# A change to a kernel

A Trainium2 kernel in raw Bass. Each change is traced through the code before it is run; then its result is given, and at the end why.

## The inputs

From the reference program:

~~~python
kernel_name = 'mk_adaln_ffn_d1_seqx_r2_9ae607'
~~~

The reference program's inputs, by name, type and shape:

~~~text
x: float32 [64, 128, 512]
itok_B_0_2: int32 [64]
L0_cond_W1: float32 [512, 128]
L0_cond_b1: float32 [128]
L0_cond_v: float32 [128]
L0_ffn_sim_matrix: float32 [512, 8]
L0_ffn_gates: float32 [8]
L0_ffn_q_proj: float32 [8, 512, 128]
L0_ffn_k_proj: float32 [8, 512, 128]
L0_ffn_v_proj: float32 [8, 512, 128]
L0_ffn_o_proj: float32 [8, 128, 512]
~~~

## The kernel

This version passes the check below. Parts that the changes do not touch are left out, as marked.

~~~python
import concourse.bass as bass
from concourse import mybir
from contextlib import ExitStack
class Tile:
    RING = 6
    def __init__(self, lap, c):
        self.lap, self.c = lap, c
    def back(self, d):
        return Tile(self.lap, self.c - d)
    @property
    def n(self):
        return self.lap * self.RING + self.c
    def slot(self, ring):
        return self.c % ring
    def turn(self, ring):
        return self.lap * (self.RING // ring) + self.c // ring
def routed_ffn_kernel(nc: bass.Bass, x, itok, W1, b1, v, sim, gates, wq, wk, wv, wo, out):
    fp32, fp16, i32 = mybir.dt.float32, mybir.dt.float16, mybir.dt.int32
    ALU = mybir.AluOpType
    ACT = mybir.ActivationFunctionType
    AX = mybir.AxisListType
    B, S, C = x.shape
    P = 128
    A = W1.shape[1]
    E = sim.shape[1]
    D = wq.shape[2]
    NC = C // P
    D3 = 3 * D
    assert S == P and A == P and D == P
    EPS = 1e-12
    NEG = -1e30
    OFF = 1e9
    SX = 16.0
    SW = 64.0
    SA = 64.0
    ISQ = float(D) ** -0.5
    LAGS = (0, 1, 2, 3, 4, 5)
    LAG_M, LAG_A, LAG_O = LAGS[2], LAGS[4], LAGS[5]
    LOOP_FROM = LAG_O + (B - LAG_O) % Tile.RING
    LAPS = (B - LOOP_FROM) // Tile.RING
    XR = Tile.RING
    ctx = ExitStack()
    with ctx:
        def sb(name, shape, dt=fp32):
            return ctx.enter_context(nc.sbuf_tensor(name, shape, dt))
        def pb(name, shape, dt=fp32):
            return ctx.enter_context(nc.psum_tensor(name, shape, dt))
        def sem(name):
            return ctx.enter_context(nc.semaphore(name))
        ident = sb("ident", [P, P])
        ident16 = sb("ident16", [P, P], fp16)
        ones = sb("ones", [P, P])
        after_j = sb("after_j", [P, S])
        before_j = sb("before_j", [P, S])
# ... lines 55 to 60 left out
        NT = 5
# ... lines 62 to 71 left out
        sim_norm = sb("sim_norm", [P, E])
        sim_hi = sb("sim_hi", [P, NC, E], fp16)
        sim_lo = sb("sim_lo", [P, NC, E], fp16)
        halves = sb("halves", [P, E])
        bit_e = sb("bit_e", [P, E])
        ones16 = sb("ones16", [P, P], fp16)
        zeros16 = sb("zeros16", [P, C], fp16)
        sig = sb("sig", [P, E])
        WR = 2
        w_raw = sb("w_raw", [P, WR, NC * D3])
        wo_raw = sb("wo_raw", [P, WR, C])
        w_hi = sb("w_hi", [P, E, NC, D3], fp16)
        w_lo = sb("w_lo", [P, E, NC, D3], fp16)
        wo_hi = sb("wo_hi", [P, E, C], fp16)
        wo_lo = sb("wo_lo", [P, E, C], fp16)
        x_sb = sb("x_sb", [P, XR, C])
        kind = sb("kind", [P, XR, NT])
        bias = sb("bias", [P, 2, S])
        bias_tmp = sb("bias_tmp", [P, S])
# ... lines 91 to 95 left out
        p1 = sb("p1", [P, S])
        sum1 = sb("sum1", [P, 2])
        p1T = sb("p1T", [P, S])
        PR = 3
        pool_hl = sb("pool_hl", [P, PR, 2, NC * S], fp16)
        pool_sq = sb("pool_sq", [P, NC, S])
        lg = sb("lg", [P, E + 1])
        norm = sb("norm", [P, 4])
        logit = sb("logit", [P, E])
        diff = sb("diff", [P, E, E])
        beats = sb("beats", [P, E, E])
        rank = sb("rank", [P, E])
        top2 = sb("top2", [P, E])
# ... lines 109 to 114 left out
        rw = sb("rw", [P, E])
        route = sb("route", [P, XR, 3, E], fp16)
        active = sb("active", [P, E])
        active_bits = sb("active_bits", [P, XR], i32)
        mask_wide = sb("mask_wide", [P, E, S], fp16)
        pooled_e = sb("pooled_e", [P, 2, E, 2, NC * S], fp16)
# ... lines 121 to 131 left out
        y_sb = sb("y_sb", [P, 2, C])
        ps_tall = pb("ps_tall", [P, NC, S])
        ps_front = pb("ps_front", [P, 512])
        ps_attn = pb("ps_attn", [P, 512])
        ps_qkv = [pb(f"ps_qkv{i}", [P, 512]) for i in range(2)]
        ps_out = pb("ps_out", [P, C])
        ps_wide = pb("ps_wide", [P, 2, 512])
        small_in = sem("small_in")
        w_in = [sem(f"w_in{i}") for i in range(WR)]
        consts_ready = sem("consts_ready")
        pool_setup = sem("pool_setup")
# ... lines 143 to 152 left out
        w_split = sem("w_split")
        x_in = [sem(f"x_in{i}") for i in range(XR)]
        y_stored = [sem(f"y_stored{i}") for i in range(2)]
        pool_steps = sem("pool_steps")
# ... lines 157 to 167 left out
        p1_ready = sem("p1_ready")
        p1T_ready = sem("p1T_ready")
        p1T_copied = sem("p1T_copied")
        pool_ready = sem("pool_ready")
        pool_hi_ready = sem("pool_hi_ready")
        pool_sq_ready = sem("pool_sq_ready")
        pool_split = sem("pool_split")
        lg_ready = sem("lg_ready")
        lg_copied = sem("lg_copied")
        route_steps = sem("route_steps")
        bit_steps = sem("bit_steps")
        masked_ready = sem("masked_ready")
        rexp_done = sem("rexp_done")
# ... lines 181 to 206 left out
        SMALL_DMAS = 6
        def after(eng, semaphore, value):
            if not isinstance(value, int) or value > 0:
                eng.wait_ge(semaphore, value)
        def stages(lap, c, peeled):
            tiles = [Tile(lap, c - lag) for lag in LAGS]
            return [None if peeled and not 0 <= t.n < B else t for t in tiles]
        def slots(eng, one_slot, laps=LAPS):
            for c in range(LOOP_FROM):
                one_slot(*stages(0, c, True))
            with eng.Fori(0, laps) as lap:
                for u in range(Tile.RING):
                    one_slot(*stages(lap, LOOP_FROM + u, False))
            for c in range(LOOP_FROM, B + LAG_O - laps * Tile.RING):
                one_slot(*stages(laps, c, True))
        block = ctx.enter_context(nc.Block())
        @block.sync
        def _(sp):
            sp.dma_start(W1_raw[:], W1.rearrange("(c p) a -> p c a", p=P)).then_inc(small_in, 16)
            sp.dma_start(x_sb[:, 0, :], x[0, :, :]).then_inc(x_in[0], 16)
            sp.dma_start(sim_sb[:], sim.rearrange("(c p) e -> p c e", p=P)).then_inc(small_in, 16)
            sp.dma_start(b1_sb[:], b1.rearrange("(a o) -> a o", o=1)).then_inc(small_in, 16)
            sp.dma_start(v_sb[:], v.rearrange("(a o) -> a o", o=1)).then_inc(small_in, 16)
            sp.dma_start(itok_sb[:], itok.rearrange("(o b) -> o b", o=1).broadcast_to([P, B])).then_inc(small_in, 16)
            sp.dma_start(sig[:], gates.rearrange("(o e) -> o e", o=1).broadcast_to([P, E])).then_inc(small_in, 16)
            for e in range(E):
                after(sp, w_split, e - WR + 1)
                raw = w_raw[:, e % WR, :].rearrange("p (c t d) -> p c t d", c=NC, t=3)
                for t, w in enumerate((wq, wk, wv)):
                    sp.dma_start(raw[:, :, t, :], w[e, :, :].rearrange("(c p) d -> p c d", p=P))\
                      .then_inc(w_in[e % WR], 16)
                sp.dma_start(wo_raw[:, e % WR, :], wo[e, :, :]).then_inc(w_in[e % WR], 16)
            def slot(F, R, M, Q, A_, O):
                if O is not None:
                    sp.wait_ge(y_ready, O.n + 1)
                    sp.dma_start(out[bass.ds(O.n, 1), :, :].rearrange("o s c -> (o s) c"),
                                 y_sb[:, O.slot(2), :]).then_inc(y_stored[O.slot(2)], 16)
                if F is None or (isinstance(F.n, int) and F.n + 1 == B):
                    return
                ahead = F.back(-1)
                sp.dma_start(x_sb[:, ahead.slot(XR), :],
                             x[bass.ds(ahead.n, 1), :, :].rearrange("o s c -> (o s) c"))\
                  .then_inc(x_in[ahead.slot(XR)], 16)
            slots(sp, slot, LAPS - 1)
            for par in range(2):
                sp.wait_ge(y_stored[par], 16 * (B // 2))
        @block.gpsimd
        def _(pool):
            steps = [0]
            def link(ins):
                steps[0] += 1
                ins.then_inc(pool_setup, 1)
                pool.wait_ge(pool_setup, steps[0])
            link(pool.memset(ident[:], 0.0))
            link(pool.affine_select(out=ident[:], in_=ident[:], compare_op=ALU.not_equal, fill=1.0, base=0,
                                    pattern=[[-1, P]], channel_multiplier=1))
            link(pool.tensor_copy(ident16[:], ident[:]))
            link(pool.memset(ones[:], 1.0))
            link(pool.memset(after_j[:], 0.0))
            link(pool.memset(before_j[:], 0.0))
            link(pool.memset(at_j[:], 0.0))
            link(pool.affine_select(out=after_j[:], in_=after_j[:], compare_op=ALU.is_ge, fill=NEG, base=0,
                                    pattern=[[-1, S]], channel_multiplier=1))
            link(pool.affine_select(out=before_j[:], in_=before_j[:], compare_op=ALU.is_ge, fill=NEG, base=0,
                                    pattern=[[1, S]], channel_multiplier=-1))
            link(pool.affine_select(out=at_j[:], in_=at_j[:], compare_op=ALU.not_equal, fill=NEG, base=0,
                                    pattern=[[-1, S]], channel_multiplier=1))
            link(pool.memset(tie[:], 0.0))
            link(pool.affine_select(out=tie[:], in_=tie[:], compare_op=ALU.is_ge, fill=-1e-37, base=0,
                                    pattern=[[-1, E], [1, E]], channel_multiplier=0))
            link(pool.memset(half[:], 0.5))
            link(pool.memset(halves[:], 0.5))
            for e in range(E):
                last = pool.memset(bit_e[:, e:e + 1], float(2 ** e))
            link(last)
            link(pool.memset(ones16[:], 1.0))
            link(pool.memset(zeros16[:], 0.0))
            pool.iota(j_int[:], pattern=[[0, 1]], base=0, channel_multiplier=1).then_inc(consts_ready, 1)
            pool.wait_ge(sim_ss_copied, 1)
            pool.tensor_tensor(out=sim_norm[:], in0=sim_norm[:], in1=halves[:], op=ALU.pow).then_inc(sim_norm_ready, 1)
            pool.wait_ge(kinds_ready, 1)
            BIAS_STEPS = 5
            def slot(F, R, M, Q, A_, O):
                if R is not None:
                    pool.wait_ge(lg_copied, R.n + 1)
                    pool.tensor_tensor(out=norm[:, 0:1], in0=lg[:, E:E + 1], in1=half[:], op=ALU.pow)\
                        .then_inc(norm_ready, 1)
                if F is None:
                    return
                kcol = kind[:, F.slot(XR), :]
                count = [0]
                def link(ins):
                    count[0] += 1
                    ins.then_inc(pool_steps, 1)
                    pool.wait_ge(pool_steps, F.n * BIAS_STEPS + count[0])
                after(pool, qkv_copied, F.n + 1 - XR)
                link(pool.tensor_copy(kcol, kinds[:, bass.ds(F.n, 1), :].rearrange("p o t -> p (o t)")))
                after(pool, max1_ready, F.n - 1)
                b = bias[:, F.slot(2), :]
                link(pool.tensor_tensor(out=b, in0=after_j[:], in1=kcol[:, 0:1].broadcast_to([P, S]), op=ALU.mult))
                link(pool.tensor_tensor(out=bias_tmp[:], in0=before_j[:], in1=kcol[:, 1:2].broadcast_to([P, S]), op=ALU.mult))
                link(pool.tensor_tensor(out=b, in0=b, in1=bias_tmp[:], op=ALU.add))
                link(pool.tensor_tensor(out=bias_tmp[:], in0=at_j[:], in1=kcol[:, 2:3].broadcast_to([P, S]), op=ALU.mult))
                pool.tensor_tensor(out=b, in0=b, in1=bias_tmp[:], op=ALU.add).then_inc(bias_ready, 1)
                assert count[0] == BIAS_STEPS
            slots(pool, slot)
        @block.scalar
        def _(act):
            act.wait_ge(small_in, 16 * SMALL_DMAS)
            act.activation(W1_hi[:], W1_raw[:], ACT.Copy, scale=SW).then_inc(W1_hi_ready, 1)
            act.activation(sig[:], sig[:], ACT.Exp, scale=-1.0).then_inc(gate_exp_ready, 1)
            for e in range(E):
                act.wait_ge(w_in[e % WR], 64 * (e // WR + 1))
                act.activation(w_hi[:, e, :, :].rearrange("p c n -> p (c n)"), w_raw[:, e % WR, :], ACT.Copy,
                               scale=SW)
                act.activation(wo_hi[:, e, :], wo_raw[:, e % WR, :], ACT.Copy, scale=SW).then_inc(w_hi_ready, 1)
            act.wait_ge(setup_done, 1)
            def slot(F, R, M, Q, A_, O):
                if F is not None:
                    act.wait_ge(xT_ready, F.n + 1)
                    act.activation(xT_hi[:], ps_tall[:], ACT.Copy, scale=SX).then_inc(xT_hi_ready, 1)
                if M is not None:
                    act.wait_ge(mask_ready, M.n + 1)
                    after(act, pooled_e_ready, M.n * E)
                    act.activation(mask_wide[:].rearrange("p e s -> p (e s)"),
                                   ps_wide[:].rearrange("p h n -> p (h n)"), ACT.Copy).then_inc(mask_copied, 1)
                if F is not None:
                    act.wait_ge(h_ready, F.n + 1)
                    act.activation(h_sb[:], ps_front[:, 0:S], ACT.Tanh, bias=b1_sb[:], scale=1.0 / (SX * SW))\
                        .then_inc(tanh_done, 1)
                if A_ is not None:
                    act.wait_ge(qkT_ready, A_.n + 1)
                    act.activation(qkT[:].rearrange("p t s -> p (t s)"), ps_attn[:, 0:2 * S], ACT.Copy)\
                        .then_inc(qkT_copied, 1)
                if F is not None:
                    act.wait_ge(max1_ready, F.n + 1)
                    act.activation(p1[:], s1[:], ACT.Exp, bias=m1[:], accum_out=sum1[:, 0:1])\
                        .then_inc(exp1_done, 1)
                if A_ is not None:
                    act.wait_ge(max2_ready, A_.n + 1)
                    act.activation(p2[:], s2[:], ACT.Exp, bias=m2[:], accum_out=sum2[:, 0:1])\
                        .then_inc(exp2_done, 1)
                if F is not None:
                    act.wait_ge(p1T_ready, F.n + 1)
                    act.activation(p1T[:], ps_front[:, 0:S], ACT.Copy).then_inc(p1T_copied, 1)
                if A_ is not None:
                    act.wait_ge(p2T_ready, A_.n + 1)
                    act.activation(p2T[:], ps_attn[:, 0:S], ACT.Copy).then_inc(p2T_copied, 1)
                if F is not None:
                    act.wait_ge(pool_ready, F.n + 1)
                    after(act, pooled_e_ready, (F.n + 1 - PR) * E)
                    act.activation(pool_hl[:, F.slot(PR), 0, :], ps_tall[:].rearrange("p c s -> p (c s)"), ACT.Copy,
                                   scale=SX).then_inc(pool_hi_ready, 1)
                    act.activation(pool_sq[:], ps_tall[:], ACT.Square).then_inc(pool_sq_ready, 1)
                if A_ is not None:
                    act.wait_ge(ao_ready, A_.n + 1)
                    act.activation(aoT[:], ps_attn[:, 0:S], ACT.Copy).then_inc(ao_copied, 1)
                    act.wait_ge(ao_e_ready, A_.n + 1)
                    act.activation(ao_hi[:, A_.slot(2), :, :], ao_e[:], ACT.Copy).then_inc(ao_hi_ready, 1)
                if R is not None:
                    act.wait_ge(masked_ready, R.n + 1)
                    act.activation(rexp[:], masked[:], ACT.Exp, bias=best[:, 2:3], accum_out=rsum[:, 0:1])\
                        .then_inc(rexp_done, 1)
                if Q is not None:
                    act.wait_ge(qkv_ready, Q.n + 1)
                    act.activation(qkv[:], ps_qkv[Q.slot(2)][:, 0:D3], ACT.Identity, scale=kind[:, Q.slot(XR), 4:5])\
                        .then_inc(qkv_copied, 1)
            slots(act, slot)
        @block.vector
        def _(dve):
            steps = [0]
            def link(ins):
                steps[0] += 1
                ins.then_inc(dve_setup, 1)
                dve.wait_ge(dve_setup, steps[0])
# ... lines 382 to 384 left out
            dve.scalar_tensor_tensor(out=W1_lo[:], in0=W1_raw[:], scalar=SW, in1=W1_hi[:], op0=ALU.mult,
                                     op1=ALU.subtract)
            dve.wait_ge(consts_ready, 1)
            dve.tensor_scalar(v_wide[:], ones[:], v_sb[:], None, ALU.mult)
            link(dve.tensor_copy(counts[:, 0:1], j_int[:]))
            link(dve.tensor_scalar(counts[:, 1:2], counts[:, 0:1], -1.0, float(S), ALU.mult, ALU.add))
# ... lines 391 to 405 left out
            dve.wait_ge(sim_ss_ready, 1)
            dve.tensor_copy(sim_norm[:], ps_front[:, 0:E]).then_inc(sim_ss_copied, 1)
            dve.wait_ge(sim_norm_ready, 1)
            link(dve.tensor_scalar(sim_norm[:], sim_norm[:], EPS, None, ALU.max))
            link(dve.reciprocal(sim_norm[:], sim_norm[:]))
            for c in range(NC):
                last = dve.tensor_tensor(out=sim_sb[:, c, :], in0=sim_sb[:, c, :], in1=sim_norm[:], op=ALU.mult)
            link(last)
            link(dve.tensor_scalar(sim_sb[:], sim_sb[:], SW, None, ALU.mult))
            link(dve.tensor_copy(sim_hi[:], sim_sb[:]))
            link(dve.tensor_tensor(out=sim_lo[:], in0=sim_sb[:], in1=sim_hi[:], op=ALU.subtract))
            dve.wait_ge(gate_exp_ready, 1)
            link(dve.tensor_scalar(sig[:], sig[:], 1.0, None, ALU.add))
            dve.reciprocal(sig[:], sig[:]).then_inc(setup_done, 1)
            dve.wait_ge(setup_done, 1)
            for e in range(E):
                dve.wait_ge(w_hi_ready, e + 1)
                dve.scalar_tensor_tensor(out=w_lo[:, e, :, :].rearrange("p c n -> p (c n)"),
                                         in0=w_raw[:, e % WR, :], scalar=SW,
                                         in1=w_hi[:, e, :, :].rearrange("p c n -> p (c n)"),
                                         op0=ALU.mult, op1=ALU.subtract)
                dve.scalar_tensor_tensor(out=wo_lo[:, e, :], in0=wo_raw[:, e % WR, :], scalar=SW,
                                         in1=wo_hi[:, e, :], op0=ALU.mult, op1=ALU.subtract).then_inc(w_split, 1)
            FRONT_STEPS, ATTN_STEPS, BIT_STEPS, ROUTE_STEPS = 2, 2, 1, 12
            class Steps:
                def __init__(self, semaphore, tile, per_tile):
                    self.semaphore, self.tile, self.per_tile, self.count = semaphore, tile, per_tile, 0
                def mark(self, ins):
                    self.count += 1
                    assert self.count <= self.per_tile
                    ins.then_inc(self.semaphore, 1)
                def wait(self):
                    dve.wait_ge(self.semaphore, self.tile.n * self.per_tile + self.count)
            def mask_experts(M, first, end):
                if M is None:
                    return
                for e in range(first, end):
                    if e == 0:
                        dve.wait_ge(mask_copied, M.n + 1)
                        after(dve, qkv_ready, M.n - 1)
                    dve.tensor_tensor(
                        out=pooled_e[:, M.slot(2), e, :, :].rearrange("p h (c s) -> p (h c) s", s=S),
                        in0=pool_hl[:, M.slot(PR), :, :].rearrange("p h (c s) -> p (h c) s", s=S),
                        in1=mask_wide[:, e:e + 1, :].broadcast_to([P, 2 * NC, S]),
                        op=ALU.mult).then_inc(pooled_e_ready, 1)
            def expert_bits(M):
                if M is None:
                    return
                steps = Steps(bit_steps, M, BIT_STEPS)
                dve.wait_ge(counts_ready, M.n + 1)
                steps.mark(dve.scalar_tensor_tensor(out=active[:], in0=ps_front[:, 0:E], scalar=0.5, in1=bit_e[:],
                                                    op0=ALU.is_gt, op1=ALU.mult))
                steps.wait()
                with nc.allow_low_precision("small integers"):
                    dve.tensor_reduce(out=active_bits[:, M.slot(XR):M.slot(XR) + 1], in_=active[:], axis=AX.X,
                                      op=ALU.add).then_inc(bits_ready, 1)
            def xT_low(F):
                dve.wait_ge(xT_hi_ready, F.n + 1)
                dve.scalar_tensor_tensor(out=xT_lo[:], in0=ps_tall[:], scalar=SX, in1=xT_hi[:],
                                         op0=ALU.mult, op1=ALU.subtract).then_inc(xT_split, 1)
            def masked_scores(F, A_):
                if F is not None:
                    front = Steps(front_steps, F, FRONT_STEPS)
                    dve.wait_ge(score_ready, F.n + 1)
                    dve.wait_ge(bias_ready, F.n + 1)
                    front.mark(dve.tensor_tensor(out=s1[:], in0=ps_front[:, 0:S], in1=bias[:, F.slot(2), :],
                                                 op=ALU.add))
                if A_ is not None:
                    attn = Steps(attn_steps, A_, ATTN_STEPS)
                    dve.wait_ge(s2_ready, A_.n + 1)
                    attn.mark(dve.scalar_tensor_tensor(out=s2[:], in0=ps_attn[:, 0:S], scalar=ISQ, in1=after_j[:],
                                                       op0=ALU.mult, op1=ALU.add))
                if F is not None:
                    front.wait()
                    dve.tensor_reduce(out=m1[:], in_=s1[:], axis=AX.X, op=ALU.max, negate=True)\
                       .then_inc(max1_ready, 1)
                if A_ is not None:
                    attn.wait()
                    dve.tensor_reduce(out=m2[:], in_=s2[:], axis=AX.X, op=ALU.max, negate=True)\
                       .then_inc(max2_ready, 1)
            def normalise(F, A_):
                if F is not None:
                    front = Steps(front_steps, F, FRONT_STEPS)
                    front.count = 1
                    dve.wait_ge(exp1_done, F.n + 1)
                    front.mark(dve.reciprocal(sum1[:, 1:2], sum1[:, 0:1]))
                if A_ is not None:
                    attn = Steps(attn_steps, A_, ATTN_STEPS)
                    attn.count = 1
                    dve.wait_ge(exp2_done, A_.n + 1)
                    attn.mark(dve.reciprocal(sum2[:, 1:2], sum2[:, 0:1]))
                if F is not None:
                    front.wait()
                    dve.tensor_scalar(p1[:], p1[:], sum1[:, 1:2], None, ALU.mult).then_inc(p1_ready, 1)
                if A_ is not None:
                    attn.wait()
                    dve.tensor_scalar(p2[:], p2[:], sum2[:, 1:2], None, ALU.mult).then_inc(p2_ready, 1)
            def pooled_low(F):
                dve.wait_ge(pool_sq_ready, F.n + 1)
                dve.scalar_tensor_tensor(out=pool_hl[:, F.slot(PR), 1, :],
                                         in0=ps_tall[:].rearrange("p c s -> p (c s)"), scalar=SX,
                                         in1=pool_hl[:, F.slot(PR), 0, :], op0=ALU.mult, op1=ALU.subtract)\
                   .then_inc(pool_split, 1)
            def weighted_attention(A_):
                dve.wait_ge(weight_wide_ready, A_.n + 1)
                dve.wait_ge(ao_copied, A_.n + 1)
                dve.tensor_tensor(out=ao_e[:], in0=ps_wide[:].rearrange("p h (e s) -> p (h e) s", s=S),
                                  in1=aoT[:].rearrange("p (o s) -> p o s", o=1).broadcast_to([P, E, S]),
                                  op=ALU.mult).then_inc(ao_e_ready, 1)
            def weighted_low(A_):
                dve.wait_ge(ao_hi_ready, A_.n + 1)
                dve.tensor_tensor(out=ao_lo[:, A_.slot(2), :, :], in0=ao_e[:], in1=ao_hi[:, A_.slot(2), :, :],
                                  op=ALU.subtract).then_inc(ao_split, 1)
            def add_x(O):
                dve.wait_ge(out_ready, O.n + 1)
                after(dve, y_stored[O.slot(2)], 16 * O.turn(2))
                dve.scalar_tensor_tensor(out=y_sb[:, O.slot(2), :], in0=ps_out[:], scalar=1.0 / (SA * SW),
                                         in1=x_sb[:, O.slot(XR), :], op0=ALU.mult, op1=ALU.add)\
                   .then_inc(y_ready, 1)
            class Router:
                def __init__(self, R):
                    self.R = R
                    self.steps = Steps(route_steps, R, ROUTE_STEPS)
                    self.mask, self.w_hi, self.w_lo = (route[:, R.slot(XR), i, :] for i in range(3))
                def take_products(self):
                    dve.wait_ge(lg_ready, self.R.n + 1)
                    dve.tensor_copy(lg[:], ps_front[:, 0:E + 1]).then_inc(lg_copied, 1)
                def guarded_norm(self):
                    dve.wait_ge(norm_ready, self.R.n + 1)
                    self.steps.mark(dve.tensor_scalar(norm[:, 1:2], norm[:, 0:1], kind[:, self.R.slot(XR), 3:4], EPS,
                                                      ALU.mult, ALU.max))
                def inverse_norm(self):
                    self.steps.wait()
                    self.steps.mark(dve.reciprocal(norm[:, 2:3], norm[:, 1:2]))
                def logit_scale(self):
                    self.steps.wait()
                    self.steps.mark(dve.tensor_scalar(norm[:, 3:4], norm[:, 2:3], kind[:, self.R.slot(XR), 4:5], None,
                                                      ALU.mult))
                def logits(self):
                    self.steps.wait()
                    self.steps.mark(dve.scalar_tensor_tensor(out=logit[:], in0=lg[:, 0:E], scalar=norm[:, 3:4],
                                                             in1=sig[:], op0=ALU.mult, op1=ALU.subtract))
                def differences(self):
                    self.steps.wait()
                    dve.tensor_tensor(out=diff[:],
                                      in0=logit[:].rearrange("p (o e) -> p o e", o=1).broadcast_to([P, E, E]),
                                      in1=logit[:].rearrange("p (e o) -> p e o", o=1).broadcast_to([P, E, E]),
                                      op=ALU.subtract)
                    dve.tensor_scalar(positive[:], logit[:], 0.0, None, ALU.is_gt)
                    self.steps.mark(dve.tensor_reduce(out=best[:, 0:1], in_=logit[:], axis=AX.X, op=ALU.max))
                def comparisons(self):
                    self.steps.wait()
                    dve.tensor_tensor(out=beats[:], in0=diff[:], in1=tie[:], op=ALU.is_gt)
                    dve.tensor_scalar(best[:, 2:3], best[:, 0:1], -1.0, 0.0, ALU.mult, ALU.min)
                    self.steps.mark(dve.tensor_scalar(best[:, 1:2], best[:, 0:1], 0.0, None, ALU.is_le))
                def ranks(self):
                    self.steps.wait()
                    self.steps.mark(dve.tensor_reduce(out=rank[:], in_=beats[:], axis=AX.X, op=ALU.add))
                def two_best(self):
                    self.steps.wait()
                    self.steps.mark(dve.tensor_scalar(top2[:], rank[:], 2.0, best[:, 1:2], ALU.is_lt, ALU.mult))
                def set_mask(self):
                    self.steps.wait()
                    self.steps.mark(dve.tensor_tensor(out=self.mask, in0=top2[:], in1=positive[:], op=ALU.max))
                def gate(self):
                    self.steps.wait()
                    dve.scalar_tensor_tensor(out=gated[:], in0=logit[:], scalar=0.0, in1=self.mask,
                                             op0=ALU.max, op1=ALU.mult)
                    self.steps.mark(dve.tensor_scalar(masked[:], self.mask, -1.0, OFF, ALU.add, ALU.mult))
                def masked_logits(self):
                    self.steps.wait()
                    dve.tensor_tensor(out=masked[:], in0=masked[:], in1=gated[:], op=ALU.add)\
                       .then_inc(masked_ready, 1)
                def inverse_sum(self):
                    dve.wait_ge(rexp_done, self.R.n + 1)
                    self.steps.mark(dve.reciprocal(rsum[:, 1:2], rsum[:, 0:1]))
                def weights(self):
                    self.steps.wait()
                    dve.tensor_scalar(rw[:], rexp[:], rsum[:, 1:2], SA, ALU.mult, ALU.mult)
                    self.steps.mark(dve.tensor_scalar(self.w_hi, rexp[:], rsum[:, 1:2], SA, ALU.mult, ALU.mult))
                def weights_low(self):
                    self.steps.wait()
                    dve.tensor_tensor(out=self.w_lo, in0=rw[:], in1=self.w_hi, op=ALU.subtract)\
                       .then_inc(route_ready, 1)
                    assert self.steps.count == ROUTE_STEPS
            def slot(F, R, M, Q, A_, O):
                def run(step, tile):
                    if tile is not None:
                        step(tile)
                router = Router(R) if R is not None else None
                def route_step(step):
                    if router is not None:
                        step(router)
                route_step(Router.take_products)
                run(xT_low, F)
                route_step(Router.guarded_norm)
                run(expert_bits, M)
                mask_experts(M, 0, 1)
                route_step(Router.inverse_norm)
                mask_experts(M, 1, 2)
                route_step(Router.logit_scale)
                masked_scores(F, A_)
                route_step(Router.logits)
                mask_experts(M, 2, 3)
                route_step(Router.differences)
                normalise(F, A_)
                route_step(Router.comparisons)
                mask_experts(M, 3, 4)
                route_step(Router.ranks)
                mask_experts(M, 4, 5)
                route_step(Router.two_best)
                run(add_x, O)
                run(pooled_low, F)
                route_step(Router.set_mask)
                mask_experts(M, 5, 6)
                route_step(Router.gate)
                run(weighted_attention, A_)
                route_step(Router.masked_logits)
                mask_experts(M, 6, 7)
                run(weighted_low, A_)
                mask_experts(M, 7, 8)
                route_step(Router.inverse_sum)
                route_step(Router.weights)
                route_step(Router.weights_low)
            slots(dve, slot)
        @block.tensor
        def _(pe):
            pe.wait_ge(consts_ready, 1)
            pe.wait_ge(sim_sq_ready, 1)
            for c in range(NC):
                last = pe.matmul(ps_front[:, 0:E], ones[:], sim_sq[:, c, :], start=(c == 0), stop=(c == NC - 1))
            last.then_inc(sim_ss_ready, 1)
            pe.wait_ge(setup_done, 1)
            def transpose_x(F):
                after(pe, pool_split, F.n)
                pe.wait_ge(x_in[F.slot(XR)], 16 * F.turn(XR) + 16)
                for c in range(NC):
                    last = pe.transpose(ps_tall[:, c, :], x_sb[:, F.slot(XR), c * P:(c + 1) * P], ident[:])
                last.then_inc(xT_ready, 1)
            def split_products(psum, pairs, semaphore):
                for i, (left, right) in enumerate(pairs):
                    last = pe.matmul(psum, left, right, start=(i == 0), stop=(i == len(pairs) - 1))
                last.then_inc(semaphore, 1)
            def hidden(F, M):
                after(pe, lg_copied, F.n)
                pe.wait_ge(xT_split, F.n + 1)
                if M is not None:
                    pe.wait_ge(bits_ready, M.n + 1)
                split_products(ps_front[:, 0:S],
                               [(w[:, c, :], t[:, c, :]) for c in range(NC)
                                for w, t in ((W1_hi, xT_hi), (W1_hi, xT_lo), (W1_lo, xT_hi))], h_ready)
            def scores(F):
                pe.wait_ge(tanh_done, F.n + 1)
                pe.matmul(ps_front[:, 0:S], v_wide[:], h_sb[:], start=True, stop=True).then_inc(score_ready, 1)
            def transpose_p1(F):
                pe.wait_ge(p1_ready, F.n + 1)
                pe.transpose(ps_front[:, 0:S], p1[:], ident[:]).then_inc(p1T_ready, 1)
            def pooling(F):
                pe.wait_ge(p1T_copied, F.n + 1)
                for c in range(NC):
                    last = pe.matmul(ps_tall[:, c, :], x_sb[:, F.slot(XR), c * P:(c + 1) * P], p1T[:],
                                     start=True, stop=True)
                last.then_inc(pool_ready, 1)
            def router_products(F):
                pe.wait_ge(pool_split, F.n + 1)
                hi = pool_hl[:, F.slot(PR), 0, :].rearrange("p (c s) -> p c s", c=NC)
                lo = pool_hl[:, F.slot(PR), 1, :].rearrange("p (c s) -> p c s", c=NC)
                pairs = [(a[:, c, :], b[:, c, :]) for c in range(NC)
                         for a, b in ((hi, sim_hi), (hi, sim_lo), (lo, sim_hi))]
                for i, (a, b) in enumerate(pairs):
                    pe.matmul(ps_front[:, 0:E], a, b, start=(i == 0), stop=(i == len(pairs) - 1))
                for c in range(NC):
                    last = pe.matmul(ps_front[:, E:E + 1], pool_sq[:, c, :], ones[:, 0:1],
                                     start=(c == 0), stop=(c == NC - 1))
                last.then_inc(lg_ready, 1)
            def widen_mask(M, R):
                pe.wait_ge(route_ready, M.n + 1)
                after(pe, ao_e_ready, M.n - (LAG_A - LAG_M))
                for e in range(E):
                    last = pe.matmul(ps_wide[:, e // 4, (e % 4) * S:(e % 4 + 1) * S],
                                     route[:, M.slot(XR), 0, e:e + 1].broadcast_to([P, P]), ident16[:],
                                     start=True, stop=True)
                last.then_inc(mask_ready, 1)
                if R is not None:
                    pe.wait_ge(lg_copied, R.n + 1)
                pe.matmul(ps_front[:, 0:E], ones16[:], route[:, M.slot(XR), 0, :], start=True, stop=True)\
                  .then_inc(counts_ready, 1)
            def widen_weights(A_, M):
                if M is not None:
                    pe.wait_ge(mask_copied, M.n + 1)
                for e in range(E):
                    for h in (1, 2):
                        last = pe.matmul(ps_wide[:, e // 4, (e % 4) * S:(e % 4 + 1) * S],
                                         route[:, A_.slot(XR), h, e:e + 1].broadcast_to([P, P]), ident16[:],
                                         start=(h == 1), stop=(h == 2))
                last.then_inc(weight_wide_ready, 1)
            def load_bits(tile):
                pe.wait_ge(bits_ready, tile.n + 1)
                pe.sem_inc(bits_seen, 1)
                return pe.value_load(active_bits[0:1, tile.slot(XR):tile.slot(XR) + 1])
            def open_bank(psum):
                pe.matmul(psum, zeros16[:, 0:P], zeros16[:, 0:psum.shape[1]],
                          start=True, stop=False)
            def close_bank(psum, semaphore):
                pe.matmul(psum[:, 0:2], zeros16[:, 0:P], zeros16[:, 0:2], start=False, stop=True).then_inc(semaphore, 1)
            def qkv_expert(Q, e, bits):
                pe.wait_ge(pooled_e_ready, Q.n * E + e + 1)
                if isinstance(Q.n, int) and Q.n == 0:
                    pe.wait_ge(w_split, e + 1)
                with pe.If((bits & (1 << e)) != 0):
                    for c in range(NC):
                        hi = pooled_e[:, Q.slot(2), e, 0, c * S:(c + 1) * S]
                        lo = pooled_e[:, Q.slot(2), e, 1, c * S:(c + 1) * S]
                        for a, b in ((hi, w_hi), (hi, w_lo), (lo, w_hi)):
                            pe.matmul(ps_qkv[Q.slot(2)][:, 0:D3], a, b[:, e, c, :], start=False, stop=False)
            def transpose_qk(A_):
                pe.wait_ge(qkv_copied, A_.n + 1)
                pe.transpose(ps_attn[:, 0:S], qkv[:, 0:D], ident[:])
                pe.transpose(ps_attn[:, S:2 * S], qkv[:, D:2 * D], ident[:]).then_inc(qkT_ready, 1)
            def attention_scores(A_):
                pe.wait_ge(qkT_copied, A_.n + 1)
                pe.matmul(ps_attn[:, 0:S], qkT[:, 0, :], qkT[:, 1, :], start=True, stop=True).then_inc(s2_ready, 1)
            def transpose_p2(A_):
                pe.wait_ge(p2_ready, A_.n + 1)
                pe.transpose(ps_attn[:, 0:S], p2[:], ident[:]).then_inc(p2T_ready, 1)
            def attention_output(A_):
                pe.wait_ge(p2T_copied, A_.n + 1)
                pe.matmul(ps_attn[:, 0:S], qkv[:, 2 * D:D3], p2T[:], start=True, stop=True).then_inc(ao_ready, 1)
            def out_expert(O, e, bits):
                hi, lo = ao_hi[:, O.slot(2), e, :], ao_lo[:, O.slot(2), e, :]
                with pe.If((bits & (1 << e)) != 0):
                    for a, b in ((hi, wo_hi), (hi, wo_lo), (lo, wo_hi)):
                        pe.matmul(ps_out[:], a, b[:, e, :], start=False, stop=False)
            def slot(F, R, M, Q, A_, O):
                def q(*experts):
                    for e in experts if Q is not None else ():
                        qkv_expert(Q, e, q_bits)
                def o(*experts):
                    for e in experts if O is not None else ():
                        out_expert(O, e, o_bits)
                def run(step, tile, *more):
                    if tile is not None:
                        step(tile, *more)
                if Q is not None:
                    q_bits = load_bits(Q)
                    open_bank(ps_qkv[Q.slot(2)][:, 0:D3])
                if O is not None:
                    o_bits = load_bits(O)
                    pe.wait_ge(ao_split, O.n + 1)
                    after(pe, y_ready, O.n)
                    open_bank(ps_out[:])
                run(transpose_x, F)
                o(0)
                q(0)
                run(widen_mask, M, R)
                o(1)
                q(1)
                run(hidden, F, M)
                run(transpose_qk, A_)
                o(2, 3)
                q(2)
                run(scores, F)
                run(attention_scores, A_)
                o(4, 5, 6)
                q(3)
                run(transpose_p1, F)
                run(transpose_p2, A_)
                run(widen_weights, A_, M)
                o(7)
                if O is not None:
                    close_bank(ps_out[:], out_ready)
                q(4)
                run(pooling, F)
                run(attention_output, A_)
                q(5, 6)
                run(router_products, F)
                q(7)
                if Q is not None:
                    close_bank(ps_qkv[Q.slot(2)][:, 0:D3], qkv_ready)
            slots(pe, slot)
_INS = ['x', 'itok_B_0_2', 'L0_cond_W1', 'L0_cond_b1', 'L0_cond_v', 'L0_ffn_sim_matrix', 'L0_ffn_gates',
        'L0_ffn_q_proj', 'L0_ffn_k_proj', 'L0_ffn_v_proj', 'L0_ffn_o_proj']
def kernel(**inputs):
    import numpy as _np
    import concourse.bacc as _bacc
    from concourse import mybir as _mybir
    from concourse.bass_utils import run_bass_kernel_spmd as _run
    nc = _bacc.Bacc("TRN2", target_bir_lowering=False, num_devices=1)
    arrays, args = {}, []
    for name in _INS:
        a = _np.ascontiguousarray(inputs[name])
        arrays[f"in_{name}_dram"] = a
        args.append(nc.dram_tensor(f"in_{name}_dram", a.shape, _mybir.dt.from_np(a.dtype), kind="ExternalInput").ap())
    shape = inputs['x'].shape
    args.append(nc.dram_tensor("out_0_dram", shape, _mybir.dt.float32, kind="ExternalOutput").ap())
    routed_ffn_kernel(nc, *args)
    r = _run(nc, [arrays], core_ids=[0])
    return r.results[0]["out_0_dram"]
~~~

## The check

Each version is built for the chip and then run in the instruction-level simulator with its race detector on. The run must end, and the outputs must be finite and agree with the reference within bounds. A version can fail by a data race, a semaphore race, a deadlock, NaN or inf, wrong values, a read of memory that it has not written, or a refusal by the build. The simulator fills memory that was never written with NaN and refuses most reads of bytes that still belong to an earlier tile.

## Change 1, to the kernel above

~~~diff
--- before.py
+++ after.py
@@ -16,6 +16,7 @@
         return self.lap * (self.RING // ring) + self.c // ring
 def routed_ffn_kernel(nc: bass.Bass, x, itok, W1, b1, v, sim, gates, wq, wk, wv, wo, out):
     fp32, fp16, i32 = mybir.dt.float32, mybir.dt.float16, mybir.dt.int32
+    bf16 = mybir.dt.bfloat16
     ALU = mybir.AluOpType
     ACT = mybir.ActivationFunctionType
     AX = mybir.AxisListType
@@ -75,9 +76,10 @@
         halves = sb("halves", [P, E])
         bit_e = sb("bit_e", [P, E])
         ones16 = sb("ones16", [P, P], fp16)
+        ones_bf = sb("ones_bf", [P, 1], bf16)
         zeros16 = sb("zeros16", [P, C], fp16)
         sig = sb("sig", [P, E])
-        WR = 2
+        WR = 3
         w_raw = sb("w_raw", [P, WR, NC * D3])
         wo_raw = sb("wo_raw", [P, WR, C])
         w_hi = sb("w_hi", [P, E, NC, D3], fp16)
@@ -99,6 +101,8 @@
         PR = 3
         pool_hl = sb("pool_hl", [P, PR, 2, NC * S], fp16)
         pool_sq = sb("pool_sq", [P, NC, S])
+        sq_hi = sb("sq_hi", [P, NC, S], bf16)
+        sq_lo = sb("sq_lo", [P, NC, S], bf16)
         lg = sb("lg", [P, E + 1])
         norm = sb("norm", [P, 4])
         logit = sb("logit", [P, E])
@@ -171,6 +175,7 @@
         pool_ready = sem("pool_ready")
         pool_hi_ready = sem("pool_hi_ready")
         pool_sq_ready = sem("pool_sq_ready")
+        sq_split = sem("sq_split")
         pool_split = sem("pool_split")
         lg_ready = sem("lg_ready")
         lg_copied = sem("lg_copied")
@@ -229,6 +234,7 @@
             sp.dma_start(v_sb[:], v.rearrange("(a o) -> a o", o=1)).then_inc(small_in, 16)
             sp.dma_start(itok_sb[:], itok.rearrange("(o b) -> o b", o=1).broadcast_to([P, B])).then_inc(small_in, 16)
             sp.dma_start(sig[:], gates.rearrange("(o e) -> o e", o=1).broadcast_to([P, E])).then_inc(small_in, 16)
+            sp.dma_start(x_sb[:, 1, :], x[1, :, :]).then_inc(x_in[1], 16)
             for e in range(E):
                 after(sp, w_split, e - WR + 1)
                 raw = w_raw[:, e % WR, :].rearrange("p (c t d) -> p c t d", c=NC, t=3)
@@ -236,6 +242,8 @@
                     sp.dma_start(raw[:, :, t, :], w[e, :, :].rearrange("(c p) d -> p c d", p=P))\
                       .then_inc(w_in[e % WR], 16)
                 sp.dma_start(wo_raw[:, e % WR, :], wo[e, :, :]).then_inc(w_in[e % WR], 16)
+                if 2 <= e < XR:
+                    sp.dma_start(x_sb[:, e, :], x[e, :, :]).then_inc(x_in[e], 16)
             def slot(F, R, M, Q, A_, O):
                 if O is not None:
                     sp.wait_ge(y_ready, O.n + 1)
@@ -244,6 +252,8 @@
                 if F is None or (isinstance(F.n, int) and F.n + 1 == B):
                     return
                 ahead = F.back(-1)
+                if isinstance(ahead.n, int) and ahead.n < XR:
+                    return
                 sp.dma_start(x_sb[:, ahead.slot(XR), :],
                              x[bass.ds(ahead.n, 1), :, :].rearrange("o s c -> (o s) c"))\
                   .then_inc(x_in[ahead.slot(XR)], 16)
@@ -281,6 +291,7 @@
             link(last)
             link(pool.memset(ones16[:], 1.0))
             link(pool.memset(zeros16[:], 0.0))
+            link(pool.memset(ones_bf[:], 1.0))
             pool.iota(j_int[:], pattern=[[0, 1]], base=0, channel_multiplier=1).then_inc(consts_ready, 1)
             pool.wait_ge(sim_ss_copied, 1)
             pool.tensor_tensor(out=sim_norm[:], in0=sim_norm[:], in1=halves[:], op=ALU.pow).then_inc(sim_norm_ready, 1)
@@ -309,18 +320,23 @@
                 link(pool.tensor_tensor(out=bias_tmp[:], in0=at_j[:], in1=kcol[:, 2:3].broadcast_to([P, S]), op=ALU.mult))
                 pool.tensor_tensor(out=b, in0=b, in1=bias_tmp[:], op=ALU.add).then_inc(bias_ready, 1)
                 assert count[0] == BIAS_STEPS
+                pool.wait_ge(pool_sq_ready, F.n + 1)
+                pool.tensor_tensor(out=sq_lo[:], in0=pool_sq[:], in1=sq_hi[:], op=ALU.subtract).then_inc(sq_split, 1)
             slots(pool, slot)
         @block.scalar
         def _(act):
             act.wait_ge(small_in, 16 * SMALL_DMAS)
             act.activation(W1_hi[:], W1_raw[:], ACT.Copy, scale=SW).then_inc(W1_hi_ready, 1)
             act.activation(sig[:], sig[:], ACT.Exp, scale=-1.0).then_inc(gate_exp_ready, 1)
-            for e in range(E):
+            def weight_high(e):
                 act.wait_ge(w_in[e % WR], 64 * (e // WR + 1))
                 act.activation(w_hi[:, e, :, :].rearrange("p c n -> p (c n)"), w_raw[:, e % WR, :], ACT.Copy,
                                scale=SW)
                 act.activation(wo_hi[:, e, :], wo_raw[:, e % WR, :], ACT.Copy, scale=SW).then_inc(w_hi_ready, 1)
             act.wait_ge(setup_done, 1)
+            def weight_part(Q, F, part):
+                if Q is None and F is not None and F.n * 3 + part < E:
+                    weight_high(F.n * 3 + part)
             def slot(F, R, M, Q, A_, O):
                 if F is not None:
                     act.wait_ge(xT_ready, F.n + 1)
@@ -330,6 +346,7 @@
                     after(act, pooled_e_ready, M.n * E)
                     act.activation(mask_wide[:].rearrange("p e s -> p (e s)"),
                                    ps_wide[:].rearrange("p h n -> p (h n)"), ACT.Copy).then_inc(mask_copied, 1)
+                weight_part(Q, F, 0)
                 if F is not None:
                     act.wait_ge(h_ready, F.n + 1)
                     act.activation(h_sb[:], ps_front[:, 0:S], ACT.Tanh, bias=b1_sb[:], scale=1.0 / (SX * SW))\
@@ -346,18 +363,23 @@
                     act.wait_ge(max2_ready, A_.n + 1)
                     act.activation(p2[:], s2[:], ACT.Exp, bias=m2[:], accum_out=sum2[:, 0:1])\
                         .then_inc(exp2_done, 1)
+                weight_part(Q, F, 1)
                 if F is not None:
                     act.wait_ge(p1T_ready, F.n + 1)
                     act.activation(p1T[:], ps_front[:, 0:S], ACT.Copy).then_inc(p1T_copied, 1)
                 if A_ is not None:
                     act.wait_ge(p2T_ready, A_.n + 1)
                     act.activation(p2T[:], ps_attn[:, 0:S], ACT.Copy).then_inc(p2T_copied, 1)
+                weight_part(Q, F, 2)
                 if F is not None:
                     act.wait_ge(pool_ready, F.n + 1)
                     after(act, pooled_e_ready, (F.n + 1 - PR) * E)
                     act.activation(pool_hl[:, F.slot(PR), 0, :], ps_tall[:].rearrange("p c s -> p (c s)"), ACT.Copy,
                                    scale=SX).then_inc(pool_hi_ready, 1)
-                    act.activation(pool_sq[:], ps_tall[:], ACT.Square).then_inc(pool_sq_ready, 1)
+                    after(act, sq_split, F.n)
+                    act.activation(pool_sq[:], ps_tall[:], ACT.Square)
+                    after(act, lg_ready, F.n)
+                    act.activation(sq_hi[:], ps_tall[:], ACT.Square).then_inc(pool_sq_ready, 1)
                 if A_ is not None:
                     act.wait_ge(ao_ready, A_.n + 1)
                     act.activation(aoT[:], ps_attn[:, 0:S], ACT.Copy).then_inc(ao_copied, 1)
@@ -418,7 +440,7 @@
             link(dve.tensor_scalar(sig[:], sig[:], 1.0, None, ALU.add))
             dve.reciprocal(sig[:], sig[:]).then_inc(setup_done, 1)
             dve.wait_ge(setup_done, 1)
-            for e in range(E):
+            def weight_low(e):
                 dve.wait_ge(w_hi_ready, e + 1)
                 dve.scalar_tensor_tensor(out=w_lo[:, e, :, :].rearrange("p c n -> p (c n)"),
                                          in0=w_raw[:, e % WR, :], scalar=SW,
@@ -426,6 +448,9 @@
                                          op0=ALU.mult, op1=ALU.subtract)
                 dve.scalar_tensor_tensor(out=wo_lo[:, e, :], in0=wo_raw[:, e % WR, :], scalar=SW,
                                          in1=wo_hi[:, e, :], op0=ALU.mult, op1=ALU.subtract).then_inc(w_split, 1)
+            def weight_part(Q, F, part):
+                if Q is None and F is not None and F.n * 3 + part < E:
+                    weight_low(F.n * 3 + part)
             FRONT_STEPS, ATTN_STEPS, BIT_STEPS, ROUTE_STEPS = 2, 2, 1, 12
             class Steps:
                 def __init__(self, semaphore, tile, per_tile):
@@ -596,25 +621,28 @@
                 def route_step(step):
                     if router is not None:
                         step(router)
+                run(xT_low, F)
                 route_step(Router.take_products)
-                run(xT_low, F)
-                route_step(Router.guarded_norm)
+                weight_part(Q, F, 0)
                 run(expert_bits, M)
                 mask_experts(M, 0, 1)
+                route_step(Router.guarded_norm)
+                mask_experts(M, 1, 2)
                 route_step(Router.inverse_norm)
-                mask_experts(M, 1, 2)
+                masked_scores(F, A_)
                 route_step(Router.logit_scale)
-                masked_scores(F, A_)
+                mask_experts(M, 2, 3)
                 route_step(Router.logits)
-                mask_experts(M, 2, 3)
+                normalise(F, A_)
+                weight_part(Q, F, 1)
                 route_step(Router.differences)
-                normalise(F, A_)
+                mask_experts(M, 3, 4)
                 route_step(Router.comparisons)
-                mask_experts(M, 3, 4)
+                mask_experts(M, 4, 5)
                 route_step(Router.ranks)
-                mask_experts(M, 4, 5)
+                run(add_x, O)
                 route_step(Router.two_best)
-                run(add_x, O)
+                weight_part(Q, F, 2)
                 run(pooled_low, F)
                 route_step(Router.set_mask)
                 mask_experts(M, 5, 6)
@@ -666,17 +694,18 @@
                     last = pe.matmul(ps_tall[:, c, :], x_sb[:, F.slot(XR), c * P:(c + 1) * P], p1T[:],
                                      start=True, stop=True)
                 last.then_inc(pool_ready, 1)
-            def router_products(F):
-                pe.wait_ge(pool_split, F.n + 1)
-                hi = pool_hl[:, F.slot(PR), 0, :].rearrange("p (c s) -> p c s", c=NC)
-                lo = pool_hl[:, F.slot(PR), 1, :].rearrange("p (c s) -> p c s", c=NC)
+            def router_products(R):
+                pe.wait_ge(pool_split, R.n + 1)
+                pe.wait_ge(sq_split, R.n + 1)
+                hi = pool_hl[:, R.slot(PR), 0, :].rearrange("p (c s) -> p c s", c=NC)
+                lo = pool_hl[:, R.slot(PR), 1, :].rearrange("p (c s) -> p c s", c=NC)
                 pairs = [(a[:, c, :], b[:, c, :]) for c in range(NC)
                          for a, b in ((hi, sim_hi), (hi, sim_lo), (lo, sim_hi))]
                 for i, (a, b) in enumerate(pairs):
                     pe.matmul(ps_front[:, 0:E], a, b, start=(i == 0), stop=(i == len(pairs) - 1))
                 for c in range(NC):
-                    last = pe.matmul(ps_front[:, E:E + 1], pool_sq[:, c, :], ones[:, 0:1],
-                                     start=(c == 0), stop=(c == NC - 1))
+                    pe.matmul(ps_front[:, E:E + 1], sq_hi[:, c, :], ones_bf[:], start=(c == 0), stop=False)
+                    last = pe.matmul(ps_front[:, E:E + 1], sq_lo[:, c, :], ones_bf[:], start=False, stop=(c == NC - 1))
                 last.then_inc(lg_ready, 1)
             def widen_mask(M, R):
                 pe.wait_ge(route_ready, M.n + 1)
@@ -751,35 +780,33 @@
                     open_bank(ps_qkv[Q.slot(2)][:, 0:D3])
                 if O is not None:
                     o_bits = load_bits(O)
+                run(transpose_x, F)
+                run(router_products, R)
+                q(0)
+                run(widen_mask, M, R)
+                if O is not None:
                     pe.wait_ge(ao_split, O.n + 1)
                     after(pe, y_ready, O.n)
                     open_bank(ps_out[:])
-                run(transpose_x, F)
                 o(0)
-                q(0)
-                run(widen_mask, M, R)
-                o(1)
                 q(1)
                 run(hidden, F, M)
                 run(transpose_qk, A_)
-                o(2, 3)
+                o(1)
                 q(2)
                 run(scores, F)
                 run(attention_scores, A_)
-                o(4, 5, 6)
-                q(3)
+                o(2, 3, 4)
+                q(3, 4)
                 run(transpose_p1, F)
                 run(transpose_p2, A_)
                 run(widen_weights, A_, M)
-                o(7)
+                o(5, 6, 7)
                 if O is not None:
                     close_bank(ps_out[:], out_ready)
-                q(4)
                 run(pooling, F)
                 run(attention_output, A_)
-                q(5, 6)
-                run(router_products, F)
-                q(7)
+                q(5, 6, 7)
                 if Q is not None:
                     close_bank(ps_qkv[Q.slot(2)][:, 0:D3], qkv_ready)
             slots(pe, slot)
~~~

### Trace

**Step 1. The hunks in order.**
- Adds dtype `bf16` and buffer `ones_bf` [P,1]; `WR` goes 2→3, which deepens `w_raw`, `wo_raw` and the `w_in` list.
- Adds `sq_hi`, `sq_lo` (bf16) and semaphore `sq_split`.
- SP: x[1] is loaded early, x[2..5] inside the weight loop; slots skip `ahead.n < XR`.
- Pool: `ones_bf` memset; a subtract into `sq_lo` after the bias.
- ACT: weight splits move into slots; Square is written twice, with waits on `sq_split` and `lg_ready`.
- DVE: weight splits move into slots; router, mask and `add_x` steps are reordered.
- PE: `router_products` takes R at the head of the next slot and uses bf16 squares; `open_bank(ps_out)` and the expert groups move.

**Step 2. Space and indices.** `ps_out` with the other seven PSUM banks suggests C ≤ 512. At 512, `WR=3` adds 6144+2048 bytes and the squares add 2048. The large printed buffers come to about 145 KiB of roughly 208 KiB; the omitted declarations cannot be summed. No sign of overflow.

**Step 3. Do the weight loads deadlock?** SP e=0,1,2 need no wait. e=3 needs `w_split>=1`, e=6 needs 4, e=7 needs 5. ACT and DVE guards `F.n * 3 + part < E` give slot 0: 0,1,2; slot 1: 3,4,5; slot 2: 6,7; part 2 of slot 2 is 8, skipped. `w_split` 1 comes in slot 0, which needs only x[0]. The value 5 comes in slot 1 part 1, which needs x[1], issued before the loop. e=7 is used in slot 2 part 1, later. x[2] is issued at e=2; x[3] after the first split. No cycle on SP.

**Step 4. Is a raw slot overwritten early?** e=3 reuses slot 0 after `w_split>=1`; DVE's split of 0 waited for `w_hi_ready`, so ACT has read it too. `w_in[0]` gets its second 64 only after ACT met the first 64, so no wait mixes increments.

**Step 5. ACT against DVE within parts.** Part 0: ACT comes after xT and mask copies. In slot 2 the mask copy needs `mask_ready` for M=0, which PE sends after `router_products(1)`; its inputs come from slot 1. PE's later `lg_copied` wait is met because DVE takes products before part 0. Part 1: ACT follows exp1, DVE follows `normalise`. Part 2: ACT needs `p1T_ready`, enabled by `p1_ready` from `normalise`. Each DVE part finds its ACT part reachable. Q is None only for c=0,1,2 while F exists, and `LOOP_FROM>=5`, so the loop body never compares an expression. PE's `w_split, e + 1` wait at Q=0 (c=3) covers later use.

**Step 6. x ring.** F.n=4 gives ahead=5, skipped. F.n=5 gives ahead=6 into slot 0; SP has just waited `y_ready>=1` for O=0, the last reader. In the middle, F=n loads over tile n-5, which is O. With F.n+1==B it returns. Each slot still receives one 16 per turn.

**Step 7. Squares: overwrites.** ACT writes `pool_sq` for F after `sq_split>=F.n`, so Pool has read tile F-1. It writes `sq_hi` after `lg_ready>=F.n`, so PE has read F-1. Does anything protect `sq_lo` from PE? Pool writes it after `pool_sq_ready>=F.n+1`, which follows ACT's `lg_ready` wait, so the chain reaches it. `pool_sq_ready` sits on the second Square; the Trainium skill's PSUM page makes ScalarE's queue strict FIFO, and the increment fires on completion of the later instruction, with the first one ahead of it. DVE's `pooled_low` also waits for it, so ACT and DVE do not meet in the `ps_tall` bank.

**Step 8. Squares: cycle?** In slot c PE's router for c-1 needs `sq_split>=c`, from Pool at the end of its slot c-1, which needs ACT's `pool_sq_ready>=c`. ACT in slot c-1 needs `lg_ready>=c-1`, from PE at the head of slot c-1, before `pooling`. DVE then sends `lg_copied`; Pool begins slot c with the norm, then the bias that `masked_scores` needs. For c=0 both `after` waits vanish. At c=B only R remains, and Pool still does its norm. This closes.

**Step 9. Legality and values.** Pool reads and writes SBUF only. Both matmul operands are bf16; `ones_bf` is set before `consts_ready`. The first `sq_hi` has start at c=0 and everything later has start False, so one group accumulates in column E. Its start clears bits but not data, and columns 0:E are already finished. Hi plus lo keeps about 16 bits of each square, averaged over C terms, so the norm error is far below the visible scale unless a routing comparison is nearly tied.

**Step 10. `ps_front`.** At slot c the router writes after `pool_split>=c`, which follows `p1T_copied` for c-1. DVE's bits for the prior M were awaited in the prior `hidden`. The counts matmul waits `lg_copied>=R.n+1`; `hidden` waits for `lg_copied>=F.n` and `bits_ready`. At c=B the previous slot had F, so `hidden` ran. At c=B+1 there is no router, and `load_bits(Q)` for B-2 waits for its bits before the new counts. Ordered.

**Step 11. The moved `ao_split` wait.** What did it cover at the slot head? `transpose_x` relies on `pool_split`; `widen_mask` has its own `ao_e_ready` wait. At c=3, without A_, the earlier mask in `ps_wide` is covered by `q(0)`'s `pooled_e_ready`, still before `widen_mask`. `transpose_qk` follows the moved wait, so ACT's `aoT` copy is ordered. `y_ready>=O.n` still precedes `open_bank(ps_out)`.

**Step 12. `pool_hl` and DVE order.** Router reads now come one slot later. ACT overwrites tile F-3 after `pooled_e_ready` of `(F.n-2)*E`; masks of F-3 follow its routing, hence its products. The router steps keep their sequence and twelve marks. `guarded_norm` waits for `norm_ready` after `lg_copied` was sent. `add_x` now comes before `two_best`: `out_ready` needs q(3,4), filled last slot, then `p1_ready`, `p2_ready` and `mask_copied`, all earlier on DVE and ACT. No cycle.

**Step 13. Weighing.** No fault is found. The riskiest new access is Pool's write of `sq_lo` beside PE's late read of it, closed by `after(act, lg_ready, F.n)` ahead of `pool_sq_ready`. A routing flip from the bf16 squares is a small remainder, and so are the omitted lines. The forecast is a pass.

Verdict before the run: it passes the check (chance of passing: 88 in 100).

### Result

The version passed the check.

## Why change 1 passed

A near version deadlocked:

~~~text
DeadlockException: Deadlock detected!
simulate(): machine quiescent with 65 timeline(s) still parked — deadlock:
  core 0 I-102: parked on SemWait { wait: SyncWait { sync_type: semaphore, id: 176, ant_name: Some("y_ready"), wait_mode: sem_ge_imm, wait_value: Some(1), wait_reg: None }, receive_overhead_ns: 0 }
  core 0 I-1416: parked on SemWait { wait: SyncWait { sync_type: semaphore, id: 115, ant_name: Some("w_hi_ready"), wait_mode: sem_ge_imm, wait_value: Some(7), wait_reg: None }, receive_overhead_ns: 7 }
[cut]
~~~

From that version to this one:

~~~diff
--- before.py
+++ after.py
@@ -347,9 +347,9 @@
                     act.activation(mask_wide[:].rearrange("p e s -> p (e s)"),
                                    ps_wide[:].rearrange("p h n -> p (h n)"), ACT.Copy).then_inc(mask_copied, 1)
+                weight_part(Q, F, 0)
                 if F is not None:
                     act.wait_ge(h_ready, F.n + 1)
                     act.activation(h_sb[:], ps_front[:, 0:S], ACT.Tanh, bias=b1_sb[:], scale=1.0 / (SX * SW))\
                         .then_inc(tanh_done, 1)
-                weight_part(Q, F, 0)
                 if A_ is not None:
                     act.wait_ge(qkT_ready, A_.n + 1)
~~~

The easiest place to break is slot 2, where expert 6 is split. DVE runs `weight_part(Q, F, 0)` before `run(expert_bits, M)` and parks on `dve.wait_ge(w_hi_ready, e + 1)`, value 7. ACT must therefore reach `weight_high(6)` without needing M=0's bits. Here its part 0 stands before `act.wait_ge(h_ready, F.n + 1)`. Ahead of it are the `xT_ready` and `mask_ready` waits, which PE meets before `hidden`, using routes DVE finished in slot 1.

In the near version ACT's part 0 followed the Tanh. ACT then waited for `h_ready` 3, PE's `hidden` waited for `pe.wait_ge(bits_ready, M.n + 1)`, and DVE sent those bits only after `w_hi_ready` 7: a cycle. The message prints `w_hi_ready` with wait value 7. The `y_ready` wait for 1 is likely SP's first store wait, a consequence. The ACT and PE waits are in the cut part, so those links come from the code.

Slots 0 and 1 have no M, so `hidden` skips the bits wait there, which fits the stop at 7 and not at 1 or 4. The rule comes from the code: each engine's stream meets its waits in program order, so the high half must be reachable before anything that depends on work behind DVE's low half.

The trace in hindsight. The forecast was right. Step 5 decided it: it placed ACT's part 0 after the xT and mask copies and found slot 2's `mask_ready` obtainable. It did not name the closing dependency, `hidden` on `bits_ready` and those bits behind DVE's part 0, and step 13 called the `sq_lo` write the riskiest instead. The result settles step 2's space sum, at the build, and, for the simulator, step 13's doubt about a routing flip from bf16 squares. Step 2 rested on a C of 512 and omitted declarations, and step 13 left the omitted lines open. Behaviour on a chip is not run.

To carry over. When setup work split between two engines is moved into a pipelined loop, check for the first slot of each stage combination that the producer's half comes before any wait whose signal lies behind the consumer's half, here `h_ready` through `bits_ready`.
